# A change to a kernel

A Trainium2 kernel in raw Bass. Each change is traced through the code before it is run; then its result is given, and at the end why.

## The inputs

From the reference program:

~~~python
kernel_name = 'mk_recurrent_d2_jaxref_r8_7d2e1e'
~~~

The reference program's inputs, by name, type and shape:

~~~text
L0_attn_Z: float32 [8, 512, 128]
L0_attn_in_proj_w: float32 [512, 128]
L0_attn_conv_w: float32 [256, 4]
L0_attn_conv_b: float32 [256]
L0_attn_x_proj_w: float32 [40, 256]
L0_attn_dt_proj_w: float32 [256, 8]
L0_attn_dt_proj_b: float32 [256]
L0_attn_A_log: float32 [256, 16]
L0_attn_D: float32 [256]
L0_attn_out_proj_w: float32 [128, 256]
L0_attn_mlp_w1: float32 [512, 128]
L0_attn_mlp_b1: float32 [512]
L0_attn_mlp_w2: float32 [128, 512]
L0_attn_mlp_b2: float32 [128]
L0_attn_norm1_w: float32 [128]
L0_ffn_Wg: float32 [128, 24]
L0_ffn_W1: float32 [24, 128, 512]
L0_ffn_b1: float32 [24, 512]
L0_ffn_W2: float32 [24, 512, 128]
L0_ffn_b2: float32 [24, 128]
L0_ffn_ln_hid_w: float32 [4, 512]
L0_ffn_ln_hid_b: float32 [4, 512]
L0_ffn_ln_out_w: float32 [128]
L0_ffn_ln_out_b: float32 [128]
L1_attn_gamma: float32 [128]
L1_attn_w_qkv: float32 [3072, 128]
L1_attn_w_out: float32 [128, 1024]
L1_ffn_wg: float32 [128, 128]
L1_ffn_we: float32 [128, 128, 128]
~~~

## The kernel

This version passes the check below. Parts that the changes do not touch are left out, as marked.

~~~python
from contextlib import ExitStack
import numpy as np
import concourse.bass as bass
from concourse import mybir
F32 = mybir.dt.float32
BF16 = mybir.dt.bfloat16
U32 = mybir.dt.uint32
ALU = mybir.AluOpType
ACT = mybir.ActivationFunctionType
AX_X = mybir.AxisListType.X
P = 128
B, L, D = 8, 512, 128
N_TOK = B * L
NT = N_TOK // P
TB = L // P
DI, DS, DTR, KC = 256, 16, 8, 4
HALF = DI // P
DFF = 512
FC = DFF // P
PAD = L + KC - 1
HG, E0, C0, HID = 4, 24, 86, 512
E1, C1 = 128, 32
class Chain:
    def __init__(self, eng, sem):
        self.eng, self.sem, self.n = eng, sem, 0
# ... lines 26 to 30 left out
class Scope:
    def __init__(self, nc, ctx, tag):
        self.nc, self.ctx, self.tag = nc, ctx, tag
    def sb(self, name, shape, dt=F32):
        return self.ctx.enter_context(self.nc.sbuf_tensor(f"{self.tag}_{name}", shape, dt))
    def ps(self, name, shape, dt=F32):
        return self.ctx.enter_context(self.nc.psum_tensor(f"{self.tag}_{name}", shape, dt))
    def sem(self, name):
        return self.ctx.enter_context(self.nc.semaphore(f"{self.tag}_{name}"))
class Arena:
    def __init__(self, buf):
        self.buf, self.used = buf, 0
    def sb(self, name, shape, dt=F32):
        per_row = int(np.prod(shape[1:]))
        words = -(-per_row * mybir.dt.size(dt) // 4)
        part = self.buf[0:shape[0], self.used:self.used + words]
        self.used += words
        assert self.used <= self.buf.shape[1], name
        if dt is not F32:
            part = part.bitcast(dt)[:, 0:per_row]
        dims = "abcd"[:len(shape) - 1]
        return part.rearrange(f"p ({' '.join(dims)}) -> p {' '.join(dims)}", **dict(zip(dims, shape[1:])))
def bcast(ap, n):
    return ap.unsqueeze(2).broadcast_to([ap.shape[0], ap.shape[1], n])
def layernorm_stage(nc, src_dram, xn_dram, x_rows, xn_rows, xnT, ident, tag, loads):
    G = 4
# ... lines 57 to 74 stand in the diff
        stored = s.sem("stored")
        block = ctx.enter_context(nc.Block())
# ... lines 77 to 85 stand in the diff
                sp.wait_ge(normed, g + 1)
                sp.dma_start(xn_dram[:, g * G:(g + 1) * G, :], xn_rows[:, g * G:(g + 1) * G, :]).then_inc(stored, 16)
            sp.wait_ge(stored, 16 * steps)
            if loads:
                sp.wait_ge(consts_in, 16 * len(loads))
# ... lines 91 to 113 stand in the diff
                pe.wait_ge(consts_in, 16 * len(loads))
            for g in range(steps):
                pe.wait_ge(normed, g + 1)
                if g >= 4:
                    pe.wait_ge(evacuated, g - 3)
                for j in range(G):
                    last = nc.tensor.transpose(pt[:, g % 4, j * P:(j + 1) * P], xn_rows[:, g * G + j, :], ident)
# ... lines 121 to 140 stand in the diff
        activated = s.sem("activated")
        block = ctx.enter_context(nc.Block())
        @block.vector
        def _(dve):
# ... lines 145 to 176 stand in the diff
    for _ in beside:
        pass
PE_SLOTS, ACT_SLOTS = 4, 2
def scan_stage(nc, w, xT, zT, spare, beside):
    PAIRS = DS // 2
    STEPS = B * PAIRS
# ... lines 183 to 189 stand in the diff
        dtr = s.sb("dtr", [DTR, L])
        dt = s.sb("dt", [P, 2, 2, L])
        u = s.sb("u", [P, 2, 2, L])
        lost = spare.sb("lost", [P, L])
# ... lines 194 to 224 left out
        block = ctx.enter_context(nc.Block())
        def pairs_added(i):
            return sum(not beside.pool_busy(n + 1) for n in range(i))
        def scalar_steps(act):
            link = Chain(act, a_chain)
            def copy_dt_rank(b):
# ... lines 231 to 233 left out
                nc.scalar.activation(dtr[:, :], p_x[96:96 + DTR, :], ACT.Copy).then_inc(dr_copied, 1)
# ... lines 235 to 251 left out
            def decays(i, h):
# ... lines 253 to 258 left out
                for j in range(2):
                    ins = nc.scalar.activation(dA[:, m % 4, j, 1:L], dt[:, b % 2, h, 1:L], ACT.Exp,
                                               scale=negA[:, h, 2 * q + j:2 * q + j + 1])
# ... lines 262 to 321 left out
                    nc.tensor.matmul(p_y[:, h, :], w["ident"], st[:, (2 * i + h) % RS, 1, :], start=(q == 0),
                                     stop=False)
                else:
                    pe.wait_ge(pair_added, 2 * pairs_added(i) + h + 1)
                nc.tensor.matmul(p_y[:, h, :], w["ident"], st[:, (2 * i + h) % RS, 0, :],
                                 start=(q == 0 and not beside.pool_busy(i + 1)),
                                 stop=(q == PAIRS - 1)).then_inc(hc_used, 1)
# ... lines 329 to 464 left out
        def _(act):
            side_by_side(scalar_steps(act), beside.scalar(act))
        @block.tensor
        def _(pe):
            side_by_side(tensor_steps(pe), beside.tensor(pe))
        @block.gpsimd
        def _(pool):
            side_by_side(pool_steps(pool), beside.pool(pool))
        @block.vector
        def _(dve):
            side_by_side(vector_steps(dve), beside.vector(dve))
        @block.sync
        def _(sp):
            beside.sync(sp)
def mamba_output_stage(nc, w, yT, xn_rows, s_rows, beside):
    with ExitStack() as ctx:
        s = Scope(nc, ctx, "mo")
        z = s.sb("z", [P, NT, D])
        zT = s.sb("zT", [P, 2, L])
        hT = s.sb("hT", [P, 2, FC, L])
        sq = s.sb("sq", [P, TB, D])
# ... lines 486 to 495 left out
        root_ready = s.sem("root_ready")
# ... lines 497 to 504 left out
        beside.s_ready = s_ready
        block = ctx.enter_context(nc.Block())
# ... lines 507 to 522 left out
                    ins = nc.tensor.transpose(p_t[:, b % 2, j * P:(j + 1) * P], z[:, b * TB + j, :], w["ident"])
# ... lines 524 to 544 left out
        def scalar_steps(act):
# ... lines 546 to 551 left out
            for b in range(B):
# ... lines 553 to 556 left out
                for f in range(FC):
# ... lines 558 to 561 left out
                    nc.scalar.activation(hT[:, b % 2, f, :], p_h[:, n % 3, :], ACT.Gelu,
                                         bias=w["b1"][:, f:f + 1]).then_inc(h_ready, 1)
# ... lines 564 to 566 left out
        def vector_steps(dve):
# ... lines 568 to 573 left out
            def scale(v, t, signal):
# ... lines 575 to 582 left out
            for b in range(B + 1):
# ... lines 584 to 591 left out
                if b:
                    dve.wait_ge(root_ready, b)
# ... lines 594 to 607 left out
            dve.wait_ge(root_ready, B + 1)
# ... lines 609 to 612 left out
        def _(pe):
            side_by_side(tensor_steps(pe), beside.tensor(pe))
        @block.scalar
        def _(act):
            side_by_side(scalar_steps(act), beside.scalar(act))
        @block.vector
        def _(dve):
            side_by_side(vector_steps(dve), beside.vector(dve))
        @block.gpsimd
        def _(pool):
            side_by_side((None for _ in range(2 * B + 1)), beside.pool(pool))
        @block.sync
        def _(sp):
            beside.sync(sp)
# ... lines 627 to 629 left out
def gate_rows(GT, t, n=1):
    stripe, at = divmod(t, GT_BATCHES * TB)
    return GT[32 * stripe:32 * stripe + E0, at * P:(at + n) * P]
# ... lines 633 to 646 stand in the diff
        mx = scratch.sb("mx", [P, NT, 8])
        ix = scratch.sb("ix", [P, NT, 8], U32)
        idx = scratch.sb("idx", [P, 2, NT])
        lo_e = scratch.sb("lo_e", [P, 2, NT])
# ... lines 651 to 659 left out
        R = [scratch.sb(f"R{k}", [P, NT, 2, HI], BF16) for k in range(2)]
        S = scratch.sb("S", [P, NT])
        d21 = scratch.sb("d21", [P, NT])
        g = scratch.sb("g", [P, 2, NT])
# ... lines 664 to 670 stand in the diff
        logits = s.sem("logits")
        logits_used = s.sem("logits_used")
# ... lines 673 to 678 left out
        table = s.sem("table")
        back_ready = s.sem("back_ready")
# ... lines 681 to 698 stand in the diff
                    n = k * NCH + c
                    if n >= 2:
                        pe.wait_ge(count_used, n - 1)
                    cols = TC * E
# ... lines 703 to 706 left out
                    last = k == 0
                    ins = nc.tensor.matmul(out, w["ones"],
                                           acc[k][:, c * steps_c:(c + 1) * steps_c, :].rearrange("p a b -> p (a b)"),
                                           start=False, stop=last)
                    if k:
# ... lines 712 to 717 stand in the diff
                    t = i * groups + h
                    for k in range(2):
                        ins = nc.tensor.matmul(p_t[:, h * 2 * HI:(h + 1) * 2 * HI], A[k][:, t, :],
                                               R[k][:, t, :, :].rearrange("p a b -> p (a b)"),
# ... lines 722 to 727 stand in the diff
                        pe.wait_ge(g_copied, b - 1)
# ... lines 729 to 751 stand in the diff
            link(ins)
            for t in range(NT):
# ... lines 754 to 756 left out
            v.tensor_tensor(ex[:, :, :], lg[:, :, :], bcast(mx[:, :, 0], E), ALU.subtract).then_inc(shifted, 1)
# ... lines 758 to 779 left out
            for k in range(2):
# ... lines 781 to 786 left out
                dve.wait_ge(count_used, (k + 1) * NCH)
# ... lines 788 to 827 left out
            pt = p_t[:, 0:groups * 2 * HI].rearrange("p (h a c) -> p h a c", h=groups, a=2)
            link(v.tensor_scalar(tabf[:, :, :], pt[:, :, 0, :], float(NT), None, ALU.mult))
            link(v.tensor_tensor(tabf[:, :, :], tabf[:, :, :], pt[:, :, 1, :], ALU.add))
            if groups > 1:
                pass
            link(v.tensor_copy(r.tab[:, :, :], tabf[:, :, :]))
            if r.GT is not None:
# ... lines 835 to 840 stand in the diff
    AHEAD = 2
    WORDS = 10752
    def __init__(self, nc, ctx, w, r, arena, xn_dram, W1, y1_dram, r_dram, W2, y2_dram):
        self.nc, self.w, self.r = nc, w, r
        self.xn_rows = xn_dram.rearrange("p t d -> (p t) d")
# ... lines 846 to 856 left out
        self.yk = middle.sb("yk", [P, 4, 2, HID])
        self.hb = middle.sb("hb", [P, 4, HID])
        self.ro = middle.sb("ro", [P, 6, HID])
        self.rg = second.sb("rg", [C0, 3, HG, HID])
        self.rT = second.sb("rT", [P, 3, FC * C0])
        self.out2 = second.sb("out2", [C0, 2, HG, D])
        self.stats = s.sb("stats", [P, NT, 6])
# ... lines 864 to 870 stand in the diff
        self.biased = s.sem("biased")
        self.combined = s.sem("combined")
        self.var_ready = s.sem("var_ready")
        self.root_ready = s.sem("root_ready")
        self.scale_ready = s.sem("scale_ready")
        self.centred = s.sem("centred")
# ... lines 877 to 886 left out
        self.gathered_y = [s.sem(f"gathered_y{i}") for i in range(4)]
# ... lines 888 to 893 left out
    def sync(self, sp):
# ... lines 895 to 904 left out
        sp.wait_ge(self.piece_made, 5 * E0)
# ... lines 906 to 915 left out
        for e in range(E0):
            if 1 <= e and e + 2 < E0:
                sp.wait_ge(self.product2, HG * e)
# ... lines 919 to 922 left out
        for i in range(2):
            sp.wait_ge(self.stored2[i], 16 * (E0 // 2))
    def pool(self, pool):
        nc, r = self.nc, self.r
        def gather_x(e):
# ... lines 928 to 931 left out
            for h in range(HG):
                nc.gpsimd.indirect_dma_start(
                    out=self.xg[:, e % 4, h, :], out_offset=None, in_=self.xn_rows,
                    in_offset=bass.IndirectOffsetOnAxis(ap=r.tab[:, h, e:e + 1], axis=0),
                ).then_inc(self.gathered1[e % 4], 16)
# ... lines 937 to 943 stand in the diff
                        in_offset=bass.IndirectOffsetOnAxis(ap=r.back[:, k, t:t + 1], axis=0),
                    ).then_inc(self.gathered_y[t % 4], 16)
        def weigh(u):
            pool.wait_ge(self.centred, 2 * u + 2)
# ... lines 948 to 953 left out
        def gather_r(e):
            if e >= E0:
                return
            if e >= 3:
                pool.wait_ge(self.turned2, HG * (e - 2))
# ... lines 959 to 968 left out
        for i in range(2):
            pool.wait_ge(self.stored1[i], 16 * (E0 // 2))
# ... lines 971 to 977 left out
        for i in range(3):
            pool.wait_ge(self.stored_r[i], 16 * len(range(i, self.UNITS, 3)))
# ... lines 980 to 985 left out
    def tensor(self, pe):
        nc, w, bank = self.nc, self.w, self.bank
        def turn(e):
# ... lines 989 to 991 left out
            pe.wait_ge(self.gathered1[e % 4], 16 * HG * (e // 4 + 1))
# ... lines 993 to 997 left out
        for e in range(E0):
            for h in range(HG):
# ... lines 1000 to 1005 left out
                nc.tensor.matmul(bank[0:C0, k % 2, :], self.xgT[:, e % 2, h * C0:(h + 1) * C0],
                                 self.w1[:, e % 3, :], start=True, stop=True).then_inc(self.piece_made, 1)
                if h == 3 and e + 1 < E0:
                    turn(e + 1)
# ... lines 1010 to 1024 stand in the diff
            e, h = divmod(n, HG)
            pe.wait_ge(self.rT_ready, n + 1)
# ... lines 1027 to 1034 left out
        for n in range(E0 * HG):
            e, h = divmod(n, HG)
            if h == 0:
                pe.wait_ge(self.gathered2[e % 3], 16 * HG * (e // 3 + 1))
            if n:
                pe.wait_ge(self.rT_ready, n)
            else:
                pe.wait_ge(self.combined, NT)
# ... lines 1043 to 1050 left out
    def scalar(self, act):
        nc, bank, ro = self.nc, self.bank, self.ro
        def copy_turned(e):
            act.wait_ge(self.piece_made, 5 * e + 1)
            nc.scalar.activation(self.xgT[:, e % 2, :], bank[:, 5 * e % 2, 0:HG * C0], ACT.Copy).then_inc(
                self.piece_read, 1)
        copy_turned(0)
        for e in range(E0):
            if e >= 2:
                act.wait_ge(self.stored1[e % 2], 16 * (e // 2))
            for h in range(HG):
                k = 5 * e + 1 + h
                act.wait_ge(self.piece_made, k + 1)
                nc.scalar.activation(self.out1[:, e % 2, h, :], bank[0:C0, k % 2, :], ACT.Copy).then_inc(
                    self.piece_read, 1)
                if h == 1:
                    yield
# ... lines 1068 to 1073 stand in the diff
                act.wait_ge(self.var_ready, 2 * u)
                t = slice(2 * u - 2, 2 * u)
                nc.scalar.activation(self.rstd[:, t], self.nm[:, t], ACT.Sqrt).then_inc(self.root_ready, 1)
# ... lines 1077 to 1082 left out
            if 2 <= u < self.UNITS + 2:
                n = u - 2
                act.wait_ge(self.scale_ready, n + 1)
                if n >= 3:
                    act.wait_ge(self.stored_r[n % 3], 16 * (n // 3))
                for t in range(2 * n, 2 * n + 2):
# ... lines 1089 to 1094 stand in the diff
            act.wait_ge(self.product2, HG * (e + 1))
            if e >= 2:
                act.wait_ge(self.stored2[e % 2], 16 * (e // 2))
            nc.scalar.activation(self.out2[:, e % 2, :, :].rearrange("p a b -> p (a b)"), bank[0:C0, 1, :],
                                 ACT.Copy).then_inc(self.out2_ready, 1)
        for e in range(E0):
            for h in range(HG):
# ... lines 1102 to 1105 left out
                nc.scalar.activation(self.rT[:, n % 3, :], bank[:, 0, 0:FC * C0], ACT.Copy).then_inc(self.rT_ready, 1)
# ... lines 1107 to 1111 left out
    def vector(self, dve):
        nc, r, v = self.nc, self.r, self.nc.vector
        link = Chain(dve, self.chain)
        for _ in range(E0 + 1):
            yield
        for u in range(self.UNITS + 4):
# ... lines 1118 to 1131 stand in the diff
                    v.tensor_scalar(self.nm[:, t:t + 1], self.mv[:, t, 1:2], 1e-6, None, ALU.add).then_inc(
                        self.var_ready, 1)
            if 1 <= u <= self.UNITS:
                dve.wait_ge(self.root_ready, u)
                t = slice(2 * u - 2, 2 * u)
                link(v.reciprocal(self.rstd[:, t], self.rstd[:, t]))
                v.scalar_tensor_tensor(out=self.nm[:, t], in0=self.mv[:, t, 0], scalar=-1.0, in1=self.rstd[:, t],
                                       op0=ALU.mult, op1=ALU.mult).then_inc(self.scale_ready, 1)
            yield
class Moe0Output:
    HALF_TILES = NT // 2
    def __init__(self, nc, ctx, w, r, y2_dram, xn_rows, s_rows, x_dram, x_rows):
        self.nc, self.w, self.r = nc, w, r
        self.y2_rows = y2_dram.rearrange("h e c n -> (h e c) n")
        self.xn_rows, self.s_rows, self.x_dram, self.x_rows = xn_rows, s_rows, x_dram, x_rows
        s = Scope(nc, ctx, "e4")
        self.yk = s.sb("yk", [P, 4, 2, D])
        self.o = s.sb("o", [P, NT, D])
        self.stats = s.sb("stats", [P, NT, 6])
        self.mv = s.sb("mv", [P, NT, 2])
        self.rstd = s.sb("rstd", [P, NT])
        self.nm = s.sb("nm", [P, NT])
        self.bank = s.ps("bank", [P, TB * D])
# ... lines 1155 to 1157 left out
        self.x_in = s.sem("x_in")
        self.biased = s.sem("biased")
        self.combined = s.sem("combined")
        self.var_ready = s.sem("var_ready")
        self.root_ready = s.sem("root_ready")
        self.scale_ready = s.sem("scale_ready")
        self.centred = s.sem("centred")
# ... lines 1165 to 1167 left out
    def sync(self, sp):
        sp.dma_start(self.x_rows[:, :, :], self.x_dram).then_inc(self.x_in, 16)
        sp.wait_ge(self.x_in, 16)
    def pool(self, pool):
        nc, r, w = self.nc, self.r, self.w
# ... lines 1173 to 1179 stand in the diff
                        in_offset=bass.IndirectOffsetOnAxis(ap=r.back[:, k, t:t + 1], axis=0),
                    ).then_inc(self.gathered[t % 4], 16)
# ... lines 1182 to 1190 left out
    def weigh_on_pool(self, pool, q):
        nc, w = self.nc, self.w
        o = self.o[:, 4 * q:4 * q + 4, :]
        pool.wait_ge(self.centred, 4 * q + 4)
# ... lines 1195 to 1199 left out
    def tensor(self, pe):
        for b in range(B):
            if b:
                pe.wait_ge(self.combined, TB * b)
            for j in range(TB):
                t = b * TB + j
                ins = self.nc.tensor.matmul(self.bank[:, j * D:(j + 1) * D], gate_rows(self.r.GT, t),
                                            expert_biases(self.w["b2_experts"], t), start=True, stop=True)
            ins.then_inc(self.biased, 1)
            yield
            yield
    def scalar(self, act):
        nc = self.nc
        def roots(h):
            t = slice(h * self.HALF_TILES, (h + 1) * self.HALF_TILES)
            act.wait_ge(self.var_ready, h + 1)
            nc.scalar.activation(self.rstd[:, t], self.nm[:, t], ACT.Sqrt).then_inc(self.root_ready, 1)
        def centre(t):
            nc.scalar.activation(self.o[:, t, :], self.o[:, t, :], ACT.Identity, scale=self.rstd[:, t:t + 1],
                                 bias=self.nm[:, t:t + 1]).then_inc(self.centred, 1)
# ... lines 1220 to 1237 left out
        link = Chain(dve, self.chain)
# ... lines 1239 to 1289 left out
SIM_AT = [(1, 384), (2, 0), (1, 0), (0, 0)]
PT_AT = [(0, 0), (1, 0), (2, 0), (1, 384)]
PT_BANK = (0, 1, 0)
def attention_fold_stage(nc, w, xn_rows, xaT, M, N):
    with ExitStack() as ctx:
        s = Scope(nc, ctx, "af")
        sq = s.sb("sq", [P, 8, D])
# ... lines 1297 to 1305 left out
        root_ready = s.sem("root_ready")
# ... lines 1307 to 1309 left out
        turned = s.sem("turned")
        xaT_ready = s.sem("xaT_ready")
        block = ctx.enter_context(nc.Block())
        @block.sync
        def _(sp):
            sp.dma_start(qkv[:, :, :], w["qkv_dram"]).then_inc(w_in, 16)
            sp.dma_start(wo[:, :, :], w["wo_dram"]).then_inc(w_in, 16)
            sp.wait_ge(w_in, 32)
        @block.tensor
        def _(pe):
            pe.wait_ge(w_in, 32)
            for n in range(4):
                for j in range(4):
                    h = (n % 2) * 4 + j
                    if n < 2:
                        ins = nc.tensor.matmul(p_w[:, n, j * D:(j + 1) * D], qkv[:, h, :], qkv[:, NH + h, :],
                                               start=True, stop=True)
                    else:
                        ins = nc.tensor.matmul(p_w[:, n, j * D:(j + 1) * D], qkv[:, 2 * NH + h, :], wo[:, h, :],
                                               start=True, stop=True)
                ins.then_inc(folded, 1)
            for b in range(B):
                pe.wait_ge(xa_ready, b // 2 + 1)
                if b >= 4:
                    pe.wait_ge(xaT_ready, b - 3)
                for j in range(TB):
                    ins = nc.tensor.transpose(p_x[:, b % 4, j * P:(j + 1) * P], xa[:, b * TB + j, :], w["ident"])
                ins.then_inc(turned, 1)
        @block.scalar
        def _(act):
            act.wait_ge(summed, 1)
            nc.scalar.activation(l2[:, :], l2[:, :], ACT.Sqrt).then_inc(root_ready, 1)
            for n in range(4):
                act.wait_ge(folded, n + 1)
                dst = (M if n < 2 else N)[:, (n % 2) * 512:(n % 2 + 1) * 512]
                nc.scalar.activation(dst, p_w[:, n, :], ACT.Copy, scale=SCALE if n < 2 else 1.0).then_inc(fold_copied, 1)
            for b in range(B):
                act.wait_ge(turned, b + 1)
                nc.scalar.activation(xaT[:, b, :], p_x[:, b % 4, :], ACT.Copy, scale=w["gamma"]).then_inc(xaT_ready, 1)
        @block.vector
        def _(dve):
            link = Chain(dve, chain)
            v = nc.vector
            for c in range(4):
                t = slice(c * 8, (c + 1) * 8)
                link(v.tensor_tensor(sq[:, :, :], xn_rows[:, t, :], xn_rows[:, t, :], ALU.mult))
                link(v.tensor_reduce(l2[:, t], sq[:, :, :], AX_X, ALU.add))
            v.memset(sq[:, 0, 0:1], 0.0).then_inc(summed, 1)
            dve.wait_ge(root_ready, 1)
            link(v.tensor_scalar(l2[:, :], l2[:, :], 1e-12, None, ALU.max))
            link(v.reciprocal(l2[:, :], l2[:, :]))
            link(v.tensor_scalar(l2[:, :], l2[:, :], float(D) ** 0.5, None, ALU.mult))
            for c in range(4):
                t = slice(c * 8, (c + 1) * 8)
                v.tensor_tensor(xa[:, t, :], xn_rows[:, t, :], bcast(l2[:, t], D), ALU.mult).then_inc(xa_ready, 1)
# ... lines 1365 to 1375 left out
        sums = s.sb("sums", [P, 3, 4])
# ... lines 1377 to 1388 left out
        turned = s.sem("turned")
# ... lines 1390 to 1392 left out
        beside.s_rows_added = out_used
        block = ctx.enter_context(nc.Block())
# ... lines 1395 to 1546 left out
        def _(pe):
            side_by_side(tensor_steps(pe), beside.tensor(pe))
        @block.scalar
        def _(act):
            side_by_side(scalar_steps(act), beside.scalar(act))
        @block.vector
        def _(dve):
            side_by_side(vector_steps(dve), beside.vector(dve))
        @block.gpsimd
        def _(pool):
            side_by_side((None for _ in range(NI)), beside.pool(pool))
        @block.sync
        def _(sp):
            beside.sync(sp)
# ... lines 1561 to 1569 left out
        self.xn_rows = xn_dram.rearrange("p t d -> (p t) d")
        self.y_dram, self.y_rows = y_dram, y_dram.rearrange("e c f -> (e c) f")
        self.we_dram, self.out_dram, self.outputs_stored = we_dram, out_dram, stored
        self.o, self.s_rows, self.x_rows = o, s_rows, x_rows
# ... lines 1574 to 1578 left out
        self.yk = s.sb("yk", [P, 4, 2, D])
        self.bank = s.ps("bank", [P, 512])
        self.chain = s.sem("chain")
        self.turned = s.sem("turned")
# ... lines 1583 to 1585 left out
        self.combined = s.sem("combined")
# ... lines 1587 to 1592 left out
        self.gathered_y = [s.sem(f"gathered_y{i}") for i in range(4)]
# ... lines 1594 to 1646 left out
    def tensor(self, pe):
        nc = self.nc
        def turn(g):
            pe.wait_ge(self.gathered[g % 4], 16 * (g // 4 + 1))
            if g:
                pe.wait_ge(self.copied, g)
            nc.tensor.transpose(self.bank[:, 0:P], self.xg[:, g % 4, :], self.w["ident"]).then_inc(self.turned, 1)
        turn(0)
        for g in range(self.NG):
            c = g // self.WG
            pe.wait_ge(self.xT_ready, g + 1)
            pe.wait_ge(self.w_in[c % 2], 16 * (c // 2 + 1))
            for j in range(self.EG):
                ins = nc.tensor.matmul(self.bank[0:C1, j * D:(j + 1) * D], self.xgT[:, g % 2, j * C1:(j + 1) * C1],
                                       self.we[:, c % 2, (g % self.WG) * self.EG + j, :], start=True, stop=True)
            ins.then_inc(self.product, 1)
            yield
            if g + 1 < self.NG:
                turn(g + 1)
            yield
# ... lines 1667 to 1689 left out
    def vector(self, dve):
        r, v = self.r, self.nc.vector
        link = Chain(dve, self.chain)
        yield from [None] * (self.NG + 1)
        for u in range(self.CU):
            for t in range(2 * u, 2 * u + 2):
                o = self.o[:, t, :]
                dve.wait_ge(self.gathered_y[t % 4], 32 * (t // 4 + 1))
                link(v.tensor_scalar(o, self.yk[:, t % 4, 0, :], r.wk[:, 0, t:t + 1], None, ALU.mult))
                v.scalar_tensor_tensor(out=o, in0=self.yk[:, t % 4, 1, :], scalar=r.wk[:, 1, t:t + 1], in1=o,
                                       op0=ALU.mult, op1=ALU.add).then_inc(self.combined, 1)
            yield
        yield from [None] * (2 + self.IDLE)
        for b in range(B):
            t = slice(b * TB, (b + 1) * TB)
            dve.wait_ge(self.g_ready, b // 2 + 1)
            dve.wait_ge(self.s_rows_added, NH * (b + 1))
            link(v.tensor_tensor(self.o[:, t, :], self.o[:, t, :], self.s_rows[:, t, :], ALU.mult))
            v.tensor_tensor(self.x_rows[:, t, :], self.x_rows[:, t, :], self.o[:, t, :], ALU.add).then_inc(
                self.x_ready, 1)
            if b < B - 1:
                yield
def load_stage(nc, tag, pairs):
    with ExitStack() as ctx:
        s = Scope(nc, ctx, tag)
        loaded = s.sem("loaded")
        block = ctx.enter_context(nc.Block())
        @block.sync
        def _(sp):
            for dst, src in pairs:
                sp.dma_start(dst, src).then_inc(loaded, 16)
            sp.wait_ge(loaded, 16 * len(pairs))
# ... lines 1722 to 1725 left out
        def _(pool):
            first = released[0]
            for n, following in zip(released, released[1:] + [None]):
                if following != n + 1:
                    pool.sem_clear(range(first, n + 1))
                    first = following
def program(nc, a, out):
    with ExitStack() as top:
        G = Scope(nc, top, "g")
# ... lines 1735 to 1742 left out
        outputs_stored = G.sem("outputs_stored")
# ... lines 1744 to 1761 left out
        state = G.sb("state", [P, 3 * NT * D])
        rows, xn_rows, s_rows = (state[:, k * NT * D:(k + 1) * NT * D].rearrange("p (t d) -> p t d", d=D)
                                 for k in range(3))
        with ExitStack() as moe:
# ... lines 1766 to 1769 left out
            r.wk = F.sb("wk", [P, 2, NT])
            r.GT = F.sb("GT", [64 + E0, GT_BATCHES * L])
            fw = resident(F, ["wg0", "b1_experts", "ln_w", "ln_b"])
            H = Scope(nc, moe, "mamba")
            mw = resident(H, ["xproj_T", "dt_T", "dt_b", "A_log", "D", "sel"])
            zT = H.sb("zT", [P, 2, N_TOK])
            with ExitStack() as scan:
                xT = Scope(nc, scan, "scan").sb("xT", [P, 2, N_TOK])
                with ExitStack() as inp:
                    I = Scope(nc, inp, "inp")
                    iw = resident(I, ["in_T", "conv_rows", "conv_b"])
# ... lines 1781 to 1790 stand in the diff
            ow = resident(F, ["out_T", "w1_T", "b1", "w2_T", "b2", "norm1", "b2_experts", "ln_out_w", "ln_out_b"])
            load_stage(nc, "lx", [(xn_rows[:, :, :], xn_dram)] + ow)
            ending = Moe0Output(nc, moe, w, r, y2_dram, xn_rows, s_rows, a["x"], rows)
            mamba_output_stage(nc, w, zT, xn_rows, s_rows, ending)
        clear_semaphores(nc)
        with ExitStack() as l1:
            H = Scope(nc, l1, "l1")
# ... lines 1798 to 1800 left out
            r.wk = H.sb("wk", [P, 2, NT])
            r.GT = None
            l1w = resident(H, ["wg1", "gamma", "ident_bf", "mask_bf"])
# ... lines 1804 to 1813 stand in the diff
                xaT = A_.sb("xaT", [P, B, L])
                M = A_.sb("M", [P, NH * D])
                N = A_.sb("N", [P, NH * D])
                attention_fold_stage(nc, w, xn_rows, xaT, M, N)
# ... lines 1818 to 1820 left out
def laid_out(i):
# ... lines 1822 to 1833 left out
    return {
# ... lines 1835 to 1868 left out
        "iota": np.tile(np.arange(P, dtype=np.float32), (P, 1)),
        "pcol": np.arange(P, dtype=np.float32)[:, None].copy(),
        "group_base": np.tile(np.arange(HG, dtype=np.float32) * (E0 * C0), (P, 1)),
# ... lines 1872 to 1884 left out
~~~

## The check

Each version is built for the chip and then run in the instruction-level simulator with its race detector on. The run must end, and the outputs must be finite and agree with the reference within bounds. A version can fail by a data race, a semaphore race, a deadlock, NaN or inf, wrong values, a read of memory that it has not written, or a refusal by the build. The simulator fills memory that was never written with NaN and refuses most reads of bytes that still belong to an earlier tile.

## Change 1, to the kernel above

~~~diff
--- before.py
+++ after.py
@@ -57,18 +57,17 @@
     steps = NT // G
     with ExitStack() as ctx:
         s = Scope(nc, ctx, tag)
-        sums = s.sb("sums", [P, NT])
-        nmean = s.sb("nmean", [P, NT])
-        sq = s.sb("sq", [P, G, D])
-        var = s.sb("var", [P, NT])
+        stats = s.sb("stats", [P, NT, 6])
+        mv = s.sb("mv", [P, NT, 2])
+        nm = s.sb("nm", [P, NT])
         rstd = s.sb("rstd", [P, NT])
         pt = s.ps("pt", [P, 4, L])
-        x_in = s.sem("x_in")
-        x_in2 = s.sem("x_in2")
+        x_in = [s.sem(f"x_in{i}") for i in range(4)]
         consts_in = s.sem("consts_in")
         chain = s.sem("chain")
         var_ready = s.sem("var_ready")
-        rstd_ready = s.sem("rstd_ready")
+        root_ready = s.sem("root_ready")
+        scale_ready = s.sem("scale_ready")
         normed = s.sem("normed")
         turned = s.sem("turned")
         evacuated = s.sem("evacuated")
@@ -77,9 +76,9 @@
         @block.sync
         def _(sp):
             if src_dram is not None:
-                for h in range(2):
-                    sp.dma_start(x_rows[:, h * 16:(h + 1) * 16, :],
-                                 src_dram[:, h * 16:(h + 1) * 16, :]).then_inc(x_in if h == 0 else x_in2, 16)
+                for h in range(4):
+                    sp.dma_start(x_rows[:, h * 8:(h + 1) * 8, :],
+                                 src_dram[:, h * 8:(h + 1) * 8, :]).then_inc(x_in[h], 16)
             for dst, src in loads:
                 sp.dma_start(dst, src).then_inc(consts_in, 16)
             for g in range(steps):
@@ -91,23 +90,26 @@
         @block.vector
         def _(dve):
             link = Chain(dve, chain)
-            link(nc.vector.memset(xnT[:, :, 0:KC - 1], 0.0))
-            for g in range(steps):
-                t = slice(g * G, (g + 1) * G)
-                if src_dram is not None and g == 0:
-                    dve.wait_ge(x_in, 16)
-                if src_dram is not None and g == steps // 2:
-                    dve.wait_ge(x_in2, 16)
-                link(nc.vector.tensor_reduce(sums[:, t], x_rows[:, t, :], AX_X, ALU.add))
-                link(nc.vector.tensor_scalar(nmean[:, t], sums[:, t], -1.0 / D, None, ALU.mult))
-                link(nc.vector.tensor_tensor(xn_rows[:, t, :], x_rows[:, t, :], bcast(nmean[:, t], D), ALU.add))
-                link(nc.vector.tensor_tensor(sq[:, :, :], xn_rows[:, t, :], xn_rows[:, t, :], ALU.mult))
-                link(nc.vector.tensor_reduce(var[:, t], sq[:, :, :], AX_X, ALU.add))
-                nc.vector.tensor_scalar(var[:, t], var[:, t], 1.0 / D, 1e-5, ALU.mult, ALU.add).then_inc(var_ready, 1)
-                dve.wait_ge(rstd_ready, g + 1)
-                link(nc.vector.reciprocal(rstd[:, t], rstd[:, t]))
-                nc.vector.tensor_tensor(xn_rows[:, t, :], xn_rows[:, t, :], bcast(rstd[:, t], D),
-                                        ALU.mult).then_inc(normed, 1)
+            v = nc.vector
+            link(v.memset(xnT[:, :, 0:KC - 1], 0.0))
+            for g in range(steps + 1):
+                if g < steps:
+                    t = slice(g * G, (g + 1) * G)
+                    if src_dram is not None and g % 2 == 0:
+                        dve.wait_ge(x_in[g // 2], 16)
+                    for n in range(g * G, (g + 1) * G):
+                        ins = v.bn_stats(stats[:, n, :], x_rows[:, n, :])
+                    link(ins)
+                    for n in range(g * G, (g + 1) * G):
+                        ins = v.bn_aggr(mv[:, n, :], stats[:, n, :])
+                    link(ins)
+                    v.tensor_scalar(rstd[:, t], mv[:, t, 1], 1e-5, None, ALU.add).then_inc(var_ready, 1)
+                if g:
+                    t = slice((g - 1) * G, g * G)
+                    dve.wait_ge(root_ready, g)
+                    link(v.reciprocal(rstd[:, t], rstd[:, t]))
+                    v.scalar_tensor_tensor(out=nm[:, t], in0=mv[:, t, 0], scalar=-1.0, in1=rstd[:, t],
+                                           op0=ALU.mult, op1=ALU.mult).then_inc(scale_ready, 1)
         @block.tensor
         def _(pe):
             if loads:
@@ -121,20 +123,26 @@
                 last.then_inc(turned, 1)
         @block.scalar
         def _(act):
-            for g in range(steps + 1):
+            for g in range(steps + 2):
                 if g < steps:
                     t = slice(g * G, (g + 1) * G)
                     act.wait_ge(var_ready, g + 1)
-                    nc.scalar.activation(rstd[:, t], var[:, t], ACT.Sqrt).then_inc(rstd_ready, 1)
-                if g:
-                    act.wait_ge(turned, g)
-                    nc.scalar.activation(xnT[:, g - 1, KC - 1:PAD], pt[:, (g - 1) % 4, :],
+                    nc.scalar.activation(rstd[:, t], rstd[:, t], ACT.Sqrt).then_inc(root_ready, 1)
+                if 1 <= g <= steps:
+                    act.wait_ge(scale_ready, g)
+                    for n in range((g - 1) * G, g * G):
+                        ins = nc.scalar.activation(xn_rows[:, n, :], x_rows[:, n, :], ACT.Identity,
+                                                   scale=rstd[:, n:n + 1], bias=nm[:, n:n + 1])
+                    ins.then_inc(normed, 1)
+                if g >= 2:
+                    act.wait_ge(turned, g - 1)
+                    nc.scalar.activation(xnT[:, g - 2, KC - 1:PAD], pt[:, (g - 2) % 4, :],
                                          ACT.Copy).then_inc(evacuated, 1)
-def mamba_input_stage(nc, w, xnT, xT, zT):
+def mamba_input_stage(nc, w, xnT, xT, zT, beside):
     with ExitStack() as ctx:
         s = Scope(nc, ctx, "mi")
         taps = s.sb("taps", [P, KC, DI])
-        pj = s.ps("pj", [P, 8, L])
+        pj = s.ps("pj", [P, 3, L])
         chain = s.sem("chain")
         folded = s.sem("folded")
         product = s.sem("product")
@@ -145,32 +153,42 @@
             for k in range(KC):
                 nc.vector.tensor_tensor(taps[:, k, :], w["in_T"][:, 0:DI], w["conv_rows"][:, k, :],
                                         ALU.mult).then_inc(folded, 1)
-        @block.tensor
-        def _(pe):
+            for _ in beside.vector(dve):
+                pass
+        def tensor_steps(pe):
+            yield
             pe.wait_ge(folded, KC)
             for n in range(B * 4):
                 b, e = divmod(n, 4)
-                if n >= 8:
-                    pe.wait_ge(activated, n - 7)
+                if n >= 3:
+                    pe.wait_ge(activated, n - 2)
                 if e < HALF:
                     for k in range(KC):
-                        last = nc.tensor.matmul(pj[:, n % 8, :], taps[:, k, e * P:(e + 1) * P],
+                        last = nc.tensor.matmul(pj[:, n % 3, :], taps[:, k, e * P:(e + 1) * P],
                                                 xnT[:, b, k:k + L], start=(k == 0), stop=(k == KC - 1))
                 else:
-                    last = nc.tensor.matmul(pj[:, n % 8, :], w["in_T"][:, e * P:(e + 1) * P],
+                    last = nc.tensor.matmul(pj[:, n % 3, :], w["in_T"][:, e * P:(e + 1) * P],
                                             xnT[:, b, KC - 1:PAD], start=True, stop=True)
                 last.then_inc(product, 1)
-        @block.scalar
-        def _(act):
+                yield
+        def scalar_steps(act):
+            yield
             for n in range(B * 4):
                 b, e = divmod(n, 4)
                 act.wait_ge(product, n + 1)
                 if e < HALF:
-                    nc.scalar.activation(xT[:, e, b * L:(b + 1) * L], pj[:, n % 8, :], ACT.Silu,
+                    nc.scalar.activation(xT[:, e, b * L:(b + 1) * L], pj[:, n % 3, :], ACT.Silu,
                                          bias=w["conv_b"][:, e:e + 1]).then_inc(activated, 1)
                 else:
-                    nc.scalar.activation(zT[:, e - HALF, b * L:(b + 1) * L], pj[:, n % 8, :],
+                    nc.scalar.activation(zT[:, e - HALF, b * L:(b + 1) * L], pj[:, n % 3, :],
                                          ACT.Silu).then_inc(activated, 1)
+                yield
+        @block.tensor
+        def _(pe):
+            side_by_side(tensor_steps(pe), beside.tensor(pe))
+        @block.scalar
+        def _(act):
+            side_by_side(scalar_steps(act), beside.scalar(act))
 def side_by_side(main, beside):
     for _ in main:
         next(beside, None)
@@ -183,7 +201,7 @@
     RS = 4
     with ExitStack() as ctx:
         s = Scope(nc, ctx, "sc")
-        negA = s.sb("negA", [P, 2, DS])
+        negA = spare.sb("negA", [P, 2, DS])
         bc3 = s.sb("bc3", [96, 2, L], BF16)
         rest = spare.sb("rest", [96, L])
         mid = spare.sb("mid", [96, L], BF16)
@@ -633,14 +651,19 @@
 def expert_biases(b, t):
     stripe = t // (GT_BATCHES * TB)
     return b[32 * stripe:32 * stripe + E0, :]
-def routing_stage(nc, w, r, xnT, wg, cfg, tag, scratch):
+class Programs:
+    def __init__(self, tensor, scalar, vector):
+        self.tensor, self.scalar, self.vector = tensor, scalar, vector
+def routing_programs(nc, ctx, w, r, xnT, wg, cfg, tag, scratch):
     E, C, groups, LO, HI, masked_first, floor = (cfg[x] for x in ("E", "C", "groups", "LO", "HI", "masked", "floor"))
+    gaps = cfg["gaps"]
     steps = NT // groups
     width = groups * E
     TC = 16 if E < 32 else 4
     NCH = NT // TC
+    PL = min(NCH, 4)
     split = HI < E
-    with ExitStack() as ctx:
+    if True:
         s = Scope(nc, ctx, tag)
         lg = scratch.sb("lg", [P, NT, E])
         ex = scratch.sb("ex", [P, NT, E])
@@ -664,7 +687,7 @@
         den = scratch.sb("den", [P, NT])
         rows = scratch.sb("rows", [P, 2, NT])
         tabf = scratch.sb("tabf", [LO, groups, HI])
-        p_l = s.ps("p_l", [P, 4, 512])
+        p_l = s.ps("p_l", [P, PL, 512])
         p_n = s.ps("p_n", [P, 2, 512])
         p_t = s.ps("p_t", [LO, 512])
         chain = s.sem("chain")
@@ -681,18 +704,17 @@
         g_ready = s.sem("g_ready")
         g_turned = s.sem("g_turned")
         g_copied = s.sem("g_copied")
-        block = ctx.enter_context(nc.Block())
-        @block.tensor
-        def _(pe):
+        def tensor(pe):
             for t in range(NT):
                 c, j = divmod(t, TC)
                 b, q = divmod(t, TB)
-                if j == 0 and c >= 4:
-                    pe.wait_ge(logits_used, c - 3)
-                ins = nc.tensor.matmul(p_l[:, c % 4, j * E:(j + 1) * E],
+                if j == 0 and c >= PL:
+                    pe.wait_ge(logits_used, c - PL + 1)
+                ins = nc.tensor.matmul(p_l[:, c % PL, j * E:(j + 1) * E],
                                        xnT[:, b, KC - 1 + q * P:KC - 1 + (q + 1) * P], wg, start=True, stop=True)
                 if j == TC - 1:
                     ins.then_inc(logits, 1)
+            yield from [None] * gaps[0]
             pe.wait_ge(masks, 1)
             for k in range(2):
                 for c in range(NCH):
@@ -712,6 +734,7 @@
                         total = acc[0][:, steps:steps + 1, :].broadcast_to([P, steps_c, width])
                         ins = nc.tensor.matmul(out, w["ones"], total, start=False, stop=True)
                     ins.then_inc(counted, 1)
+            yield from [None] * gaps[1]
             pe.wait_ge(onehots, 1)
             for h in range(groups):
                 for i in range(steps):
@@ -722,6 +745,7 @@
                                                start=(i == 0 and k == 0), stop=(i == steps - 1 and k == 1))
             ins.then_inc(table, 1)
             if r.GT is not None:
+                yield from [None] * gaps[2]
                 pe.wait_ge(g_ready, 1)
                 for b in range(B):
                     if b >= 2:
@@ -729,23 +753,23 @@
                     for j in range(TB):
                         ins = nc.tensor.transpose(p_l[0:E, b % 2, j * P:(j + 1) * P], ex[:, b * TB + j, :], w["ident"])
                     ins.then_inc(g_turned, 1)
-        @block.scalar
-        def _(act):
+        def scalar(act):
+            yield from [None] * gaps[3]
             act.wait_ge(shifted, 1)
             nc.scalar.activation(lg[:, :, :], ex[:, :, :], ACT.Exp).then_inc(exps, 1)
             nc.scalar.activation(d21[:, :], d21[:, :], ACT.Exp).then_inc(exps, 1)
+            yield from [None] * (sum(gaps[0:3]) - gaps[3])
             if r.GT is not None:
                 for b in range(B):
                     act.wait_ge(g_turned, b + 1)
                     nc.scalar.activation(gate_rows(r.GT, b * TB, TB), p_l[0:E, b % 2, :], ACT.Copy).then_inc(g_copied, 1)
-        @block.vector
-        def _(dve):
+        def vector(dve):
             link = Chain(dve, chain)
             v = nc.vector
             for c in range(NCH):
                 dve.wait_ge(logits, c + 1)
                 v.tensor_copy(lg[:, c * TC:(c + 1) * TC, :],
-                              p_l[:, c % 4, 0:TC * E].rearrange("p (a b) -> p a b", b=E)).then_inc(logits_used, 1)
+                              p_l[:, c % PL, 0:TC * E].rearrange("p (a b) -> p a b", b=E)).then_inc(logits_used, 1)
             dve.wait_ge(logits_used, NCH)
             for t in range(NT):
                 ins = v.max(mx[:, t, :], lg[:, t, :])
@@ -835,6 +859,22 @@
                 link(v.tensor_tensor(ex[:, :, :], m[0][:, :, :], bcast(r.wk[:, 0, :], E), ALU.mult))
                 link(v.tensor_tensor(lg[:, :, :], m[1][:, :, :], bcast(r.wk[:, 1, :], E), ALU.mult))
                 v.tensor_tensor(ex[:, :, :], ex[:, :, :], lg[:, :, :], ALU.add).then_inc(g_ready, 1)
+            yield
+        return Programs(tensor, scalar, vector)
+def run_alone(nc, ctx, programs):
+    block = ctx.enter_context(nc.Block())
+    @block.tensor
+    def _(pe):
+        for _ in programs.tensor(pe):
+            pass
+    @block.scalar
+    def _(act):
+        for _ in programs.scalar(act):
+            pass
+    @block.vector
+    def _(dve):
+        for _ in programs.vector(dve):
+            pass
 class Moe0Experts:
     TILES = 2
     UNITS = NT // TILES
@@ -864,7 +904,9 @@
         self.mv = s.sb("mv", [P, NT, 2])
         self.rstd = s.sb("rstd", [P, NT])
         self.nm = s.sb("nm", [P, NT])
+        self.diag = s.sb("diag", [P, 2, 2, P])
         self.bank = s.ps("bank", [P, 2, 512])
+        self.diag_ready = s.sem("diag_ready")
         self.chain = s.sem("chain")
         self.piece_made = s.sem("piece_made")
         self.piece_read = s.sem("piece_read")
@@ -937,7 +979,7 @@
         def gather_y(u):
             for t in range(2 * u, min(2 * u + 2, NT)):
                 if t >= 4:
-                    pool.wait_ge(self.combined, t - 3)
+                    pool.wait_ge(self.biased, t - 3)
                 for k in range(2):
                     nc.gpsimd.indirect_dma_start(
                         out=self.yk[:, t % 4, k, :], out_offset=None, in_=self.y1_rows,
@@ -1010,15 +1052,21 @@
                 yield
         yield from [None] * PE_SLOTS
         for u in range(self.UNITS + 4):
-            for j in range(PE_SLOTS):
-                t = 2 * u + j
-                if j < 2 and t < NT:
+            for slot in range(PE_SLOTS):
+                t = 2 * u + slot // 2
+                if slot % 2 == 0 and t < NT:
                     if t < 2:
                         pe.wait_ge(self.piece_read, 5 * E0 - 1 + t)
                     else:
                         pe.wait_ge(self.combined, t - 1)
-                    nc.tensor.matmul(bank[:, t % 2, :], gate_rows(self.r.GT, t), expert_biases(w["b1_experts"], t), start=True,
-                                     stop=True).then_inc(self.biased, 1)
+                    nc.tensor.matmul(bank[:, t % 2, :], gate_rows(self.r.GT, t), expert_biases(w["b1_experts"], t),
+                                     start=True, stop=False)
+                    pe.wait_ge(self.gathered_y[t % 4], 32 * (t // 4 + 1))
+                    pe.wait_ge(self.diag_ready, t + 1)
+                    for k in range(2):
+                        ins = nc.tensor.matmul(bank[:, t % 2, :], self.diag[:, t % 2, k, :], self.yk[:, t % 4, k, :],
+                                               start=False, stop=(k == 1))
+                    ins.then_inc(self.biased, 1)
                 yield
         yield from [None] * PE_SLOTS
         def product(n):
@@ -1068,6 +1116,16 @@
             if e + 1 < E0:
                 copy_turned(e + 1)
             yield
+        def diagonals(t):
+            if t < NT:
+                if t >= 2:
+                    act.wait_ge(self.biased, t - 1)
+                for k in range(2):
+                    ins = nc.scalar.activation(self.diag[:, t % 2, k, :], self.w["ident"], ACT.Copy,
+                                               scale=self.r.wk[:, k, t:t + 1])
+                ins.then_inc(self.diag_ready, 1)
+        diagonals(0)
+        diagonals(1)
         yield from [None] * ACT_SLOTS
         for u in range(self.UNITS + 4):
             if 1 <= u <= self.UNITS:
@@ -1089,6 +1147,15 @@
                     nc.scalar.activation(ro[:, t % 6, :], self.hb[:, t % 4, :], ACT.Identity,
                                          scale=self.rstd[:, t:t + 1], bias=self.nm[:, t:t + 1]).then_inc(
                                              self.centred, 1)
+            if u < self.UNITS:
+                for t in range(2 * u, 2 * u + 2):
+                    act.wait_ge(self.biased, t + 1)
+                    if t >= 4:
+                        act.wait_ge(self.centred, t - 3)
+                        act.wait_ge(self.var_ready, t - 3)
+                    nc.scalar.activation(self.hb[:, t % 4, :], bank[:, t % 2, :], ACT.Copy).then_inc(
+                        self.combined, 1)
+                    diagonals(t + 2)
             yield
         yield from [None] * ACT_SLOTS
         def copy_out(e):
@@ -1118,14 +1185,6 @@
             if u < self.UNITS:
                 for t in range(2 * u, 2 * u + 2):
                     hb = self.hb[:, t % 4, :]
-                    dve.wait_ge(self.gathered_y[t % 4], 32 * (t // 4 + 1))
-                    dve.wait_ge(self.biased, t + 1)
-                    if t >= 4:
-                        dve.wait_ge(self.centred, t - 3)
-                    link(v.scalar_tensor_tensor(out=hb, in0=self.yk[:, t % 4, 0, :], scalar=r.wk[:, 0, t:t + 1],
-                                                in1=self.bank[:, t % 2, :], op0=ALU.mult, op1=ALU.add))
-                    v.scalar_tensor_tensor(out=hb, in0=self.yk[:, t % 4, 1, :], scalar=r.wk[:, 1, t:t + 1],
-                                           in1=hb, op0=ALU.mult, op1=ALU.add).then_inc(self.combined, 1)
                     dve.wait_ge(self.combined, t + 1)
                     link(v.bn_stats(self.stats[:, t, :], hb))
                     link(v.bn_aggr(self.mv[:, t, :], self.stats[:, t, :]))
@@ -1173,7 +1232,7 @@
         def gather(u):
             for t in range(2 * u, min(2 * u + 2, NT)):
                 if t >= 4:
-                    pool.wait_ge(self.combined, t - 3)
+                    pool.wait_ge(self.biased, t - 3)
                 for k in range(2):
                     nc.gpsimd.indirect_dma_start(
                         out=self.yk[:, t % 4, k, :], out_offset=None, in_=self.y2_rows,
@@ -1781,10 +1840,10 @@
                     xnT = I.sb("xnT", [P, B, PAD])
                     layernorm_stage(nc, a["x"], xn_dram, rows, xn_rows, xnT, w["ident"], "ln0",
                                     consts + iw + mw + fw)
-                    mamba_input_stage(nc, w, xnT, xT, zT)
-                    routing_stage(nc, w, r, xnT, w["wg0"],
-                                  dict(E=E0, C=C0, groups=HG, LO=C0, HI=E0, masked=True, floor=1e-9), "r0",
-                                  Arena(state[:, :]))
+                    routing = routing_programs(nc, inp, w, r, xnT, w["wg0"],
+                                               dict(E=E0, C=C0, groups=HG, LO=C0, HI=E0, masked=True, floor=1e-9,
+                                                    gaps=(8, 8, 8, 4)), "r0", Arena(state[:, :]))
+                    mamba_input_stage(nc, w, xnT, xT, zT, routing)
                 experts = Moe0Experts(nc, scan, w, r, state[:, 0:Moe0Experts.WORDS], xn_dram,
                                       a["W1"], y1_dram, r_dram, a["W2"], y2_dram)
                 scan_stage(nc, w, xT, zT, Arena(state[:, Moe0Experts.WORDS:]), experts)
@@ -1804,10 +1863,11 @@
             with ExitStack() as rt:
                 xnT = Scope(nc, rt, "rt1").sb("xnT", [P, B, PAD])
                 layernorm_stage(nc, None, xn1_dram, rows, xn_rows, xnT, w["ident"], "ln1", l1w)
-                routing_stage(nc, w, r, xnT, w["wg1"],
-                              dict(E=E1, C=C1, groups=1, LO=P, HI=E1 // 4, masked=False,
-                                   floor=float(np.finfo(np.float32).eps)), "r1",
-                              Scope(nc, rt, "r1s"))
+                routing = routing_programs(nc, rt, w, r, xnT, w["wg1"],
+                                           dict(E=E1, C=C1, groups=1, LO=P, HI=E1 // 4, masked=False,
+                                                floor=float(np.finfo(np.float32).eps), gaps=(0, 0, 0, 0)), "r1",
+                                           Scope(nc, rt, "r1s"))
+                run_alone(nc, rt, routing)
             w["qkv_dram"], w["wo_dram"] = a["qkv"], a["wo"]
             with ExitStack() as att:
                 A_ = Scope(nc, att, "att")
~~~

### Trace

1. Hunks in order.
- layernorm_stage: buffers `stats`, `mv`, `nm`; four `x_in` semaphores; `root_ready`, `scale_ready`; the normalise moves to ScalarE.
- mamba_input_stage: `pj` shrinks from 8 to 3 banks; routing runs beside it.
- scan_stage: `negA` moves to `spare`.
- routing: now generators with `gaps`; `p_l` has `PL` banks; `run_alone` added.
- Moe0Experts: `diag` and `diag_ready`; `gather_y` waits on `biased`; PE accumulates bias plus two diagonal products; ScalarE copies to `hb`; two DVE operations and their waits go.
- Moe0Output.gather: the wait changes from `combined` to `biased`.
- program: call sites.

2. Layernorm. DVE trip 0 raises `var_ready` to 1. ACT trip 0 takes the root. DVE trip 1 raises `var_ready` to 2, waits `root_ready` 1, links the reciprocal, then raises `scale_ready` to 1. ACT trip 1 does root 1, waits `scale_ready` 1 and writes tiles 0-3, with `normed` 1. ACT trip 2 waits `turned` 1 and evacuates group 0. At the tail, g=9 waits `turned` 8 and evacuates group 7. PE at g=4 waits `evacuated` 1, which ACT raises at trip 2 without needing group 4. No cycle. The new buffers take 768+256+128+128 = 1280 bytes, where the old ones took 128+128+2048+128+128 = 2560.

3. PSUM in the joint input stage. With E=24, TC=16 and NCH=2, so PL=2; `p_l` 2 + `p_n` 2 + `p_t` 1 + `pj` 3 = 8 banks, exactly the 8 the Trainium skill gives under "PSUM — Partial Sum Buffer". For E=128, NCH=8 and PL=4: 4+2+1 = 7 banks. The gate transposes use only `b % 2`. `pj` reuse: n=3 waits `activated` 1, the reader of slot 0; n=31 waits 29, the reader of n=28, slot 1. Closed.

4. Can the routing gaps deadlock? PE's first pull issues the logits for both chunks without a slot wait. PE reaches `masks` on pull 9, after products n=0..7. ACT reaches `shifted` on pull 5, after n=3, needing product 4. DVE needs the logits, then the ACT exps. PE n=7 waits `activated` 5; ACT supplies n=4 once `shifted` comes from DVE, which does not need PE beyond the logits for that. The gate turns sit on pull 25 on both engines, after n=23 on each. No cycle in the printed lines. The routing arena covers `state`, but `sp.wait_ge(stored, 16 * steps)` has finished the layernorm store, and mamba input uses `taps`, `xnT`, `xT` and `zT`.

5. `negA` in `spare`: the arena has 12288-10752 = 1536 words. Printed users: `lost` 512, `rest` 512, `mid` 256, `negA` 32, total 1312. Other users may stand in left-out lines, so the sum is not confirmed. The same holds for the 2048 bytes of `diag` against all of SBUF.

6. Experts' accumulation. For t=0 PE waits `piece_read` 119, runs the bias matmul with `start=True`, then waits `gathered_y[0]` 32 and `diag_ready` 1, and adds k=0,1. `biased` counts once per tile here, since `ins.then_inc(self.biased, 1)` sits inside the tile branch. For t=4 the pool waits `biased` 1, so both reads of `yk` slot 0 are over. At t=31 it waits 28, the tile 27 that held slot 3. This replacement is right in this class.

7. Is `hb` overwritten early? ACT at t=4 waits `centred` 1 and `var_ready` 1; the latter follows the linked `bn_stats` read of tile 0. At unit 2 ACT has centred n=0 before copying tiles 4 and 5. `diagonals(t + 2)` waits `biased` t+1, so the slot t%2 reader is done. PE t=2 waits `combined` 1, the ACT copy out of bank 0. DVE unit u needs `combined` 2u+1 from ACT unit u, which needs only `var_ready` 2u and `scale_ready` u-1, from DVE unit u-1. Closed.

8. Moe0Output.gather carries the same replacement. What does `biased` count here? `ins.then_inc(self.biased, 1)` stands after the `for j in range(TB)` loop, once per batch of four tiles: a maximum of 8. The matmul reads `GT` and `b2_experts`, and never reads `yk`. So `biased` says nothing directly about a `yk` slot being free.

9. Run the gather. t=0..3 issue eight indirect DMAs with no slot wait. t=4 waits `biased` 1. PE's b=0 has no `combined` wait, so this value arrives before anything in the printed path has read `yk[:, 0]`. The t=4 DMAs then write `yk[:, 0, k]`, the slot written by the t=0 DMAs and read by the combine of tile 0. Does another printed wait order them? Pool main is `(None for _ in range(2 * B + 1))`, with no waits; the gather itself does not wait on `gathered[0]`. The Trainium skill, in "DMA: Bandwidth & Descriptors", says that DMAs through the same engine are not ordered and that the completion semaphore is the ordering. Thus t=0 and t=4 are unordered writes to one slot, and the old read is unordered with the new write.

10. Further on. t=5 waits `biased` 2, which follows `combined` 4, so that slot is free. t=6 waits `biased` 3: PE b=2 first waits `combined` 8, which needs tiles 6 and 7 gathered, which the pool has not issued. That is a cycle. Even without it, t=12 would want `biased` 9 of at most 8. The t=4 increments of `gathered[0]` can also mix with those of t=0 toward a wait of 32.

11. Order of the findings. The t=4 gather precedes t=6 on the same pool program, so the unordered write is issued before the pool stalls. The mixed semaphore increments come only with the DMAs' completion, after their writes. The Moe0Output vector lines and the pool's driving lines are left out; a wait there could cover slot 0, in which case the hang at t=6 would be met instead. The printed lines give no such cover. The forecast is a failure in `Moe0Output`, first as a data race on `yk` slot 0, with the deadlock behind it as the runner-up.

Verdict before the run: it fails with a data race (chance of passing: 3 in 100).

### Result

The version failed with a data race.

~~~text
RaceCondition: Single-core race (core 0)
WRITE(e4_yk) without proper synchronization with prior op WRITE(e4_yk) that updates e4_gathered0 to 16, but this WRITE only waited on e4_gathered0 >= 0. Both are SDMA packets (numbered per (queue, engine) ring, over the whole run, in the order their producers registered them): prior is packets on SWDGE queue 0 (qPoolDynamic) engines 0,1,2,3,4,5,6,7,8,9,10,11,12,13,14,15 (#256 on engine 0); current is packets on SWDGE queue 0 (qPoolDynamic) engines 0,1,2,3,4,5,6,7,8,9,10,11,12,13,14,15 (#264 on engine 0): same ring (engine 0), but no packet from #256 up to (not including) #264 carries DMB or WB [cut]
Prior Instruction I-9109 :  PL DMACopy out=[dt.float32@e4_yk_set:[[1024, 128], [1, 128]]] in=[dt.float32@y2_scratch_set:[[128, 8256], [1, 128]], dt.uint32@moe_back_set:[[64, 128], [1, 1]], R[Pool_last_index_9107]] queue=qPoolDynamic mode=Copy oob_is_err=True cce_op=AluOpType.bypass single_packet=False ant_dge_precooked=False  update:S[e4_gathered0]+=16
Current Instruction I-9134 :  PL DMACopy out=[dt.float32@e4_yk_set:[[1024, 128], [1, 128]]] in=[dt.float32@y2_scratch_set:[[128, 8256], [1, 128]], dt.uint32@moe_back_set+4:[[64, 128], [1, 1]], R[Pool_last_index_9132]] queue=qPoolDynamic mode=Copy oob_is_err=True cce_op=AluOpType.bypass single_packet=False ant_dge_precooked=False  update:S[e4_gathered0]+=16
  F
~~~

## Trying a fix

Steps 8 and 9 found this fault. The message's prior write, I-9109, reads `moe_back_set` at offset 0, so it is tile 0; I-9134 reads at `+4`, so it is tile 4, eight packets later (#256, #264). `combined`, counted per tile, frees that slot of `e4_yk`.

~~~diff
--- before.py
+++ after.py
@@ -1233,5 +1233,5 @@
             for t in range(2 * u, min(2 * u + 2, NT)):
                 if t >= 4:
-                    pool.wait_ge(self.biased, t - 3)
+                    pool.wait_ge(self.combined, t - 3)
                 for k in range(2):
                     nc.gpsimd.indirect_dma_start(
~~~

Tile 4 now waits for `combined` 1, the last use of slot 0, and the wait at t=6 no longer needs tiles 6 and 7, so the cycle of step 10 goes too. The wait in `gather_y` stays, because there `biased` counts tiles and follows the reads of `yk`. No space or count is added. The remaining risk is in what the race hid: the last layer's routing under `run_alone`, and the final values. Chance of passing: 92 in 100.

The patched version passed the check.

The run confirms the forecast: the race is gone, and the run ends without a stall. The stall itself was only traced, since the failing run stopped at the race. The patched version was not run on a chip. The patch cures the fault and undoes only the faulty line. It gives up nothing sound; `gather_y` keeps `biased`, which there follows the reads of `yk`. That `combined` 1 follows "the last use of slot 0" rests on left-out vector lines, which the try did not say.

## Why change 1 failed

The deciding rule comes from the Trainium skill's page "DMA: Bandwidth & Descriptors": a shared queue does not order the writes of two DMAs, while a wait on a completion semaphore does. Before the change, the pool's wait for `combined` gave that order, likely through a wait on `gathered[0]` in left-out lines. A chip would be harmed, since a later DMA's write may land before an earlier one, and tile 0's rows can be overwritten before they are read.

The trace in hindsight. The forecast was right. Steps 8 and 9 decided it.

One claim is false. Step 7 says that ACT unit u "needs only `var_ready` 2u and `scale_ready` u-1". Among other waits, it also waits for `biased` t+1 and, from n=3, for `stored_r`, and its copies from t=4 wait for `centred` and `var_ready` t-3.

The result settles the doubt in step 11 whether a left-out wait covers slot 0: none did. The hang of step 10 was not reached, and its vector side rests on left-out lines. The patched version lacks it, since t=6 waits for `combined` 3. The arena and SBUF sums of step 5 stayed open; the pass of the patched version settles them.

To carry over. When a buffer-reuse wait is moved to another semaphore, check in each class what one increment counts and whether the incrementing instruction follows the last read of that slot; here `biased` counts tiles in `Moe0Experts` and batches in `Moe0Output`.
